# A change to a kernel

A Trainium2 kernel in Tile. Each change is traced through the code before it is run; then its result is given, and at the end why.

## The inputs

The reference program's inputs, by name, type and shape:

~~~text
x: float32 [4, 256, 256]
ctx_2048: float32 [4, 1601, 256]
pos_BxS2: int32 [4, 1601]
itok_BxS_4096_4607: int32 [4, 256]
mask_BxS2_bk0: bool [4, 1601]
L0_attn_qn_g: float32 [256]
L0_attn_qn_b: float32 [256]
L0_attn_kvn_g: float32 [256]
L0_attn_kvn_b: float32 [256]
L0_attn_Wq: float32 [256, 256]
L0_attn_bq: float32 [256]
L0_attn_Wkv: float32 [256, 512]
L0_attn_bkv: float32 [512]
L0_attn_Wo: float32 [256, 256]
L0_attn_bo: float32 [256]
L0_attn_ln_g: float32 [16]
L0_attn_ln_b: float32 [16]
L0_ffn_w_fc: float32 [1024, 256]
L0_ffn_w_proj: float32 [256, 1024]
L1_attn_norm_scale: float32 [256]
L1_attn_conv_w: float32 [256, 1, 4]
L1_attn_conv_b: float32 [256]
L1_attn_in_proj_w: float32 [768, 256]
L1_attn_dt_bias: float32 [256]
L1_attn_head_mix: float32 [16, 16]
L1_attn_out_proj_w: float32 [256, 256]
L1_xattn_Wq: float32 [2048, 256]
L1_xattn_Wk: float32 [512, 256]
L1_xattn_Wv: float32 [512, 256]
L1_xattn_Wo: float32 [256, 2048]
L1_xattn_q_norm_w: float32 [128]
L1_xattn_k_norm_w: float32 [128]
L1_ffn_w_gate: float32 [256, 8]
L1_ffn_wi_0: float32 [8, 256, 128]
L1_ffn_wi_1: float32 [8, 256, 128]
L1_ffn_wo: float32 [8, 128, 256]
~~~

## The kernel

This version passes the check below. Parts that the changes do not touch are left out, as marked.

~~~python
import math
from contextlib import ExitStack
import numpy as np
import concourse.bass as bass
import concourse.tile as tile
from concourse import mybir
from concourse._compat import with_exitstack
F32 = mybir.dt.float32
I32 = mybir.dt.int32
U8 = mybir.dt.uint8
BF16 = mybir.dt.bfloat16
AF = mybir.ActivationFunctionType
ALU = mybir.AluOpType
AX = mybir.AxisListType
PSUM = bass.MemoryType.PSUM
P = 128
B, S, D = 4, 256, 256
S2 = 1601
S2P = 1664
NC2 = 13
NKEY = S + S2
NCH = 15
NS = 12
H0, HD0 = 16, 16
NKV, REP, HD1 = 4, 4, 128
FF = 1024
NA = 3
NDB = 3
LAG = 6
NE, ME = 8, 128
NEG = -1.0e30
SCALE1 = float(np.float32(1.0) / np.sqrt(HD1).astype(np.float32))
QCLIP = 128.0 - 1e-6
PI_LO = 3.1415925
ROUND = 12582912.0
TWO_PI = (6.28125, 1.9340515e-3, 1.2556275e-6)
def _constants():
    f = np.float32
    p = np.arange(P)
    c = {}
    c["ident"] = np.eye(P, dtype=f)
    c["ones"] = np.ones((P, P), f)
    c["tri"] = np.where(p[None, :] <= p[:, None], 0.0, NEG).astype(f)
    c["hmask"] = (p[:, None] // HD0 == np.arange(8)[None, :]).astype(f)
    def interleaved(ang):
        cos, sin = np.cos(ang.astype(np.float64)), np.sin(ang.astype(np.float64))
        return np.repeat(cos, 2, 1), np.stack([-sin, sin], -1).reshape(len(ang), -1)
    def halves(ang):
        cos, sin = np.cos(ang.astype(np.float64)), np.sin(ang.astype(np.float64))
        return np.concatenate([cos, cos], 1), np.concatenate([-sin, sin], 1)
    t = np.arange(S, dtype=f)[:, None]
    freq0 = (np.arange(0, HD0, 2, dtype=f) / f(HD0)) * np.log(f(30000.0))
    freq1 = f(1.0) / f(10000.0) ** (np.arange(0, 16, 2, dtype=f) / f(16))
    for n, (cc, ss) in (("r0", interleaved(t * freq0[None])), ("r1", halves(t * freq1[None]))):
        for m, a in (("c", cc), ("s", ss)):
            c[n + m] = a.astype(f).reshape(2, P, 16).transpose(1, 0, 2).reshape(P, 32)
    freq2 = 1.0 / 10000.0 ** (np.arange(0, HD1, 2) / HD1)
    c["invf"] = np.broadcast_to(freq2.astype(f)[None], (P, 64))
    ch = p // 32
    same = ch[:, None] == ch[None, :]
    c["cum"] = (same & (p[:, None] <= p[None, :])).astype(f)
    c["first"] = (same & (p[:, None] % 32 == 0)).astype(f)
    last = p % 32 == 31
    k8 = np.arange(8)
    selc = [(last[:, None] & (4 * j + ch[:, None] <= k8[None])) for j in range(2)]
    sell = [(last[:, None] & (4 * j + ch[:, None] == k8[None])) for j in range(2)]
    c["selcum"] = np.stack(selc, 1).astype(f).reshape(P, 16)
    c["sellast"] = np.stack(sell, 1).astype(f).reshape(P, 16)
    c["selstab"] = np.broadcast_to((p == 31)[:, None], (P, 8)).astype(f)
    sx = np.zeros((P, 8), f)
    sx[:8] = k8[:, None] < k8[None]
    c["strict8"] = sx
    ex = np.zeros((P, 2, P), f)
    for j in range(2):
        ex[:8, j] = k8[:, None] == 4 * j + ch[None]
    c["expand"] = ex.reshape(P, 2 * P)
    c["dmask"] = (p[:, None] % 16 == np.arange(16)[None]).astype(f)
    c["iota8"] = np.broadcast_to((k8 - 8.0)[None], (P, 8)).astype(f)
    at, off = {}, 0
    for n, a in c.items():
        at[n] = (off, a.shape[1])
        off += a.shape[1]
    return np.ascontiguousarray(np.concatenate(list(c.values()), 1), dtype=f), at
_COLS = ("qg", "qb", "kg", "kb", "ns", "cb", "w0", "w1", "w2", "w3")
_ROWS = {"bqkv": (0, 768), "bo": (768, 256), "dtb": (1024, 256), "qnw": (1280, 128), "knw": (1408, 128)}
NROW = 1536
@with_exitstack
def decoder_kernel(ctx: ExitStack, tc: tile.TileContext, at, t, out):
    nc = tc.nc
    V, A, G, T = nc.vector, nc.scalar, nc.gpsimd, nc.tensor
    const = ctx.enter_context(tc.tile_pool(name="const", bufs=1))
    small = ctx.enter_context(tc.tile_pool(name="small", bufs=2))
    wk = ctx.enter_context(tc.tile_pool(name="wk", bufs=1))
    front = ExitStack()
    fr = front.enter_context(tc.tile_pool(name="fr", bufs=1))
    psum_of = ExitStack()
    ps = psum_of.enter_context(tc.tile_pool(name="ps", bufs=1, space=PSUM))
    ones = [4]
    count = [0]
    def uid():
        count[0] += 1
        return count[0]
    def p1(name):
        return ps.tile([P, 512], F32, tag="one", name=name, bufs=ones[0])
    def p2(name):
        return ps.tile([P, 1024], F32, tag="two", name=name, bufs=2)
    def fa(b, name, dt=F32):
        return fr.tile([P, 512], dt, tag=f"a{b}", name=name, bufs=NA)
    def fb(b, name):
        return fr.tile([P, 1024], F32, tag=f"b{b}", name=name, bufs=4)
    def db(name):
        return wk.tile([P, 1024], F32, tag="db", name=name, bufs=NDB)
    def sm(shape, tag, name, bufs=2, dt=F32):
        return small.tile(shape, dt, tag=tag, name=name, bufs=bufs)
    xs = []
    for b in range(B):
        xb = const.tile([P, 2, D], F32, tag=f"x{b}", name=f"x{b}")
        nc.sync.dma_start(out=xb, in_=t["x"][b].rearrange("(j p) d -> p j d", p=P))
        xs.append(xb)
    n_const = t["consts"].shape[1]
    cst = const.tile([P, n_const], F32, tag="cst", name="cst")
    nc.sync.dma_start(out=cst, in_=t["consts"])
    def cc(name):
        o, n = at[name]
        return cst[:, o : o + n]
    ident = cc("ident")
    cols = const.tile([P, 22], F32, tag="cols", name="cols")
    nc.sync.dma_start(out=cols, in_=t["cols"])
    def col(name, c):
        k = 2 * _COLS.index(name) + c
        return cols[:, k : k + 1]
    lng, lnb = cols[:, 20:21], cols[:, 21:22]
    qln = const.tile([P, 2], F32, tag="qln", name="qln")
    V.tensor_scalar(qln, cols[:, 20:22], 1.0 / math.sqrt(HD0), None, ALU.mult)
    nhalf = const.tile([P, 4], F32, tag="nhalf", name="nhalf")
    V.memset(nhalf, -0.5)
    hpi = const.tile([P, 1], F32, tag="hpi", name="hpi")
    V.memset(hpi, math.pi / 2)
    def row(r, name):
        o, n = _ROWS[name]
        nc.scalar.dma_start(out=r[:, 0:n], in_=t["rows"][:, o : o + n].to_broadcast([P, n]))
        return r[:, 0:n]
    qnw, knw = (row(const.tile([P, HD1], F32, tag=n, name=n), n) for n in ("qnw", "knw"))
    def weight(w, name, k0, k1, n0, n1, eng=None):
        c, n = (k1 - k0) // P, n1 - n0
        w = w[:, 0 : c * n].rearrange("p (c n) -> p c n", c=c)
        (eng or nc.sync).dma_start(out=w, in_=t[name][k0:k1, n0:n1].rearrange("(c p) n -> p c n", p=P))
        return w
    def moments(xb, nm):
        mv = sm([P, 2, 2], "mv", f"mv_{nm}")
        for j in range(2):
            st = sm([P, 6], "bnst", f"st_{nm}{j}")
            V.bn_stats(st, xb[:, j, :])
            V.bn_aggr(mv[:, j, :], st)
        return mv
    def rsqrt(v, eps, nm, n=2):
        e = sm([P, n], f"rse{n}", f"rse_{nm}")
        V.tensor_scalar(e, v, eps, 1e-30, ALU.add, ALU.max)
        r = sm([P, n], f"rsr{n}", f"rsr_{nm}")
        G.tensor_tensor(r, e, nhalf[:, :n], ALU.pow)
        return r
    def newton(v, nm, n):
        r = sm([P, n], f"nr{n}", f"nr_{nm}")
        ri = r.bitcast(I32)
        V.tensor_scalar(ri, v.bitcast(I32), 1, None, ALU.logical_shift_right)
        V.tensor_scalar(ri, ri, -1.0, float(0x5F3759DF), ALU.mult, ALU.add)
        q = sm([P, n], f"nq{n}", f"nq_{nm}")
        for _ in range(3):
            V.tensor_mul(q, r, r)
            V.scalar_tensor_tensor(q, v, -0.5, q, ALU.mult, ALU.mult)
            V.scalar_tensor_tensor(r, q, 1.5, r, ALU.add, ALU.mult)
        return r
    def twice_normed(mv, eps2, nm):
        arg = sm([P, 4], "arg", f"arg_{nm}")
        V.tensor_scalar(arg[:, 0:2], mv[:, :, 1], 1.0 + eps2, 1e-5 * eps2, ALU.mult, ALU.add)
        V.tensor_scalar(arg[:, 2:4], mv[:, :, 1], 1e-5, None, ALU.add)
        return rsqrt(arg, 0.0, nm, n=4)
    def centred(xh, xb, mv, r):
        xh = xh.rearrange("p (j d) -> p j d", j=2)
        nm = sm([P, 2], "nmr", f"nmr{uid()}", 4)
        V.scalar_tensor_tensor(nm, mv[:, :, 0], -1.0, r[:, 0:2], ALU.mult, ALU.mult)
        for j in range(2):
            A.activation(xh[:, j, :], xb[:, j, :], AF.Identity, bias=nm[:, j : j + 1], scale=r[:, j : j + 1])
        return xh
    def to_features(xh, nm):
        tp = p1(f"tp_{nm}")
        for c in range(2):
            for j in range(2):
                T.transpose(tp[:, c * 256 + j * P : c * 256 + (j + 1) * P], xh[:, j, c * P : (c + 1) * P], ident)
        return tp
    def fw(name, k, n0, n1, eng):
        w = fr.tile([P, (k // P) * (n1 - n0)], F32, tag=f"{name}{n0}", name=f"{name}{n0}")
        return weight(w, name, 0, k, n0, n1, eng)
    wqkv = fw("wqkv", D, 0, 768, nc.sync)
    bqkv, bo, dtb = (row(fr.tile([P, _ROWS[n][1]], F32, tag=n, name=n), n) for n in ("bqkv", "bo", "dtb"))
    wo0 = fw("wo0", D, 0, D, nc.sync)
    wfc = fw("wfc", D, 0, FF, nc.scalar)
    wpj = fw("wpj", FF, 0, D, nc.scalar)
    win = fw("win", D, 0, 768, nc.scalar)
    wout = fw("wout", D, 0, D, nc.scalar)
    identb = fr.tile([P, P], BF16, tag="identb", name="identb")
    G.tensor_copy(identb, ident)
    trib = fr.tile([P, 2, P], BF16, tag="trib", name="trib")
    G.memset(trib[:, 0, :], 0.0)
    G.tensor_copy(trib[:, 1, :], cc("tri"))
    gam = []
    kron = fr.tile([P, 2, 256], F32, tag="kron", name="kron")
    def shared_weights():
        for w in (wfc, wpj):
            nm = f"g{len(gam)}"
            w2 = w.rearrange("p c n -> p (c n)")
            part = sm([P, 1], "gpart", f"part{nm}")
            V.tensor_reduce(part, w2, AX.X, ALU.add, apply_absolute_value=True)
            pg = p1(f"pg{nm}")
            T.matmul(pg[:, 0:1], lhsT=cc("ones"), rhs=part, start=True, stop=True)
            gw = fr.tile([P, 1], F32, tag=nm, name=nm)
            V.tensor_scalar(gw, pg[:, 0:1], 1.0 / (FF * D), None, ALU.mult)
            hi = sm([P, 1], "ghi", f"hi{nm}")
            V.tensor_scalar(hi, gw, 1e-6, 0.5, ALU.add, ALU.mult)
            lo = sm([P, 1], "glo", f"lo{nm}")
            V.tensor_scalar(lo, hi, -1.0, None, ALU.mult)
            gam.append(gw)
            yield
            for i in range(2):
                wi = w2[:, i * 1024 : (i + 1) * 1024]
                neg = db(f"neg{nm}{i}")
                V.tensor_scalar(neg, wi, lo, None, ALU.is_lt)
                V.scalar_tensor_tensor(wi, wi, hi, neg, ALU.is_gt, ALU.subtract)
                yield
        hmr = fr.tile([P, 2, 16], F32, tag="hmr", name="hmr")
        nc.scalar.dma_start(out=hmr, in_=t["hmrep"])
        for c in range(2):
            V.tensor_mul(
                kron[:, c, :].rearrange("p (m d) -> p m d", d=16), hmr[:, c, :, None].to_broadcast([P, 16, 16]),
                cc("dmask")[:, None, :].to_broadcast([P, 16, 16]),
            )
        yield
    def self_attention(b):
# ... lines 239 to 245 left out
        yield
        xh = centred(fa(b, f"xh{b}"), xb, mv, rr)
        nrm = sm([P, 2], "nrm", f"nrm{b}")
        V.scalar_tensor_tensor(nrm, var, math.sqrt(D) * HD0 ** -0.25, rr[:, 2:4], ALU.mult, ALU.mult)
        n2 = sm([P, 2], "n2", f"n2{b}")
        V.tensor_mul(n2, nrm, nrm)
        V.tensor_scalar(n2, n2, 1.0 / HD0, None, ALU.mult)
        G.tensor_tensor(xb, xb, bo[:, None, :].to_broadcast([P, 2, D]), ALU.add)
        yield
        tp = to_features(xh, f"sa{b}")
        xx = fb(b, f"xqkv{b}").rearrange("p (e c t) -> p e c t", e=2, c=2)
        for c in range(2):
            V.tensor_scalar(xx[:, 0, c, :], tp[:, c * 256 : c * 256 + 256], col("qg", c), col("qb", c), ALU.mult, ALU.add)
        for c in range(2):
            A.activation(xx[:, 1, c, :], tp[:, c * 256 : c * 256 + 256], AF.Identity, bias=col("kb", c), scale=col("kg", c))
        yield
        qk = fb(b, f"qk{b}").rearrange("p (j n) -> p j n", j=2)
        for j in range(2):
            js = slice(j * P, (j + 1) * P)
            pq = p1(f"pq{b}{j}")
            for e in range(2):
                for c in range(2):
                    T.matmul(
                        pq[:, e * 256 : e * 256 + 256], lhsT=xx[:, e, c, js], rhs=wqkv[:, c, e * 256 : e * 256 + 256],
                        start=c == 0, stop=c == 1,
                    )
            V.tensor_add(qk[:, j, :], pq, bqkv[:, 0:512])
            yield
        v = fa(b, f"v{b}").rearrange("p (j d) -> p j d", j=2)
        pv = p1(f"pv{b}")
        for j in range(2):
            for c in range(2):
                T.matmul(
                    pv[:, j * 256 : j * 256 + 256], lhsT=xx[:, 1, c, j * P : (j + 1) * P], rhs=wqkv[:, c, 512:768],
                    start=c == 0, stop=c == 1,
                )
        V.tensor_add(v, pv.rearrange("p (j d) -> p j d", j=2), bqkv[:, None, 512:768].to_broadcast([P, 2, D]))
        hd = [P, 2, 32, HD0]
        q4 = qk.rearrange("p j (h d) -> p j h d", d=HD0)
        t1 = fb(b, f"t1{b}")
        t14 = t1.rearrange("p (j h d) -> p j h d", j=2, d=HD0)
        t2 = fb(b, f"t2{b}")
        rc = cc("r0c").rearrange("p (j d) -> p j d", j=2)
        rs = cc("r0s").rearrange("p (j d two) -> p j d two", j=2, two=2)
        for j in range(2):
            V.tensor_mul(t14[:, j], q4[:, j], rc[:, j, None, :].to_broadcast([P, 32, HD0]))
            q5 = qk[:, j, :].rearrange("p (h d two) -> p h d two", d=8, two=2)
            t25 = t2[:, j * 512 : j * 512 + 512].rearrange("p (h d two) -> p h d two", d=8, two=2)
            for e in range(2):
                G.tensor_tensor(t25[:, :, :, e], q5[:, :, :, 1 - e], rs[:, j, None, :, e].to_broadcast([P, 32, 8]), ALU.mult)
        yield
        V.tensor_add(t1, t1, t2)
        t13 = t1.rearrange("p (h d) -> p h d", d=HD0)
        mean = sm([P, 64], "hmean", f"hm{b}")
        V.tensor_reduce(mean, t13, AX.X, ALU.add)
        V.tensor_scalar(mean, mean, 1.0 / HD0, None, ALU.mult)
        V.tensor_sub(t13, t13, mean[:, :, None].to_broadcast([P, 64, HD0]))
        yield
        A.activation(t2, t1, AF.Square)
        ss = sm([P, 2, 32], "hss", f"hss{b}")
        V.tensor_reduce(ss, t2.rearrange("p (j h d) -> p j h d", j=2, d=HD0), AX.X, ALU.add)
        for j in range(2):
            V.tensor_scalar(ss[:, j, :], ss[:, j, :], n2[:, j : j + 1], 1e-5, ALU.mult, ALU.add)
        fac = newton(ss.rearrange("p j h -> p (j h)"), f"hf{b}", 64).rearrange("p (j h) -> p j h", j=2)
        for j in range(2):
            V.tensor_scalar(fac[:, j, :], fac[:, j, :], nrm[:, j : j + 1], None, ALU.mult)
        yield
        V.tensor_mul(t14, t14, fac[:, :, :, None].to_broadcast(hd))
        qkn = t1.rearrange("p (j n) -> p j n", j=2)
        yield
        tq = to_features(qkn[:, :, 0:256], f"q{b}")
        qT = fa(b, f"qT{b}")
        V.tensor_scalar(qT, tq, qln[:, 0:1], qln[:, 1:2], ALU.mult, ALU.add)
        tk = to_features(qkn[:, :, 256:512], f"k{b}")
        kT = fa(b, f"kT{b}")
        A.activation(kT, tk, AF.Identity, bias=lnb, scale=lng)
        kT = kT.rearrange("p (c t) -> p c t", c=2)
        qT = qT.rearrange("p (c t) -> p c t", c=2)
        a = fb(b, f"a{b}")[:, 0:512].rearrange("p (j d) -> p j d", j=2)
        yield
        for g in range(4):
            c, h0 = g // 2, 4 * (g % 2)
            qm = fb(b, f"qm{b}{g}").rearrange("p (h t) -> p h t", h=4)
            G.tensor_tensor(
                qm, qT[:, c, None, :].to_broadcast([P, 4, S]), cc("hmask")[:, h0 : h0 + 4, None].to_broadcast([P, 4, S]), ALU.mult
            )
            yield
            for j in range(2):
                js = slice(j * P, (j + 1) * P)
                nk = P * (j + 1)
                sc = p2(f"sc{b}{j}{g}")
                s3 = sc[:, 0 : 4 * nk].rearrange("p (h k) -> p h k", h=4)
                per = 512 // nk
                for i in range(0, 4, per):
                    mask = trib[:, None, 1 - j : 2, :].to_broadcast([P, per, j + 1, P]).rearrange("p h i k -> p h (i k)")
                    T.matmul(s3[:, i : i + per, :], lhsT=identb, rhs=mask, start=True, stop=False)
                    for hh in range(i, i + per):
                        T.matmul(
                            s3[:, hh, :], lhsT=qm[:, hh, js], rhs=kT[:, c, 0:nk], start=False, stop=hh == i + per - 1,
                        )
                mx = sm([P, 4], "mx4", f"mx{b}{j}{g}", 4)
                V.tensor_reduce(mx, s3, AX.X, ALU.max, negate=True)
                yield
                e = fb(b, f"sm{b}{j}{g}").rearrange("p (h k) -> p h k", h=4)
                sums = sm([P, 4], "sums", f"sum{b}{j}{g}", 4)
                for hh in range(4):
                    A.activation(
                        e[:, hh, 0:nk], s3[:, hh, :], AF.Exp, bias=mx[:, hh : hh + 1],
                        accum_out=sums[:, hh : hh + 1],
                    )
                V.reciprocal(sums, sums)
                yield
                pT = fb(b, f"pT{b}{j}{g}").rearrange("p (k n) -> p k n", k=2)
                for kc in range(j + 1):
                    tp = p1(f"tpp{b}{j}{g}{kc}")
                    for hh in range(4):
                        T.transpose(tp[:, hh * P : (hh + 1) * P], e[:, hh, kc * P : (kc + 1) * P], ident)
                    A.copy(pT[:, kc, :], tp)
                yield
                po = p1(f"po{b}{j}{g}")
                for hh in range(4):
                    hs = slice((4 * g + hh) * 16, (4 * g + hh + 1) * 16)
                    for kc in range(j + 1):
                        T.matmul(
                            po[:, hh * 16 : hh * 16 + 16], lhsT=pT[:, kc, hh * P : (hh + 1) * P], rhs=v[:, kc, hs],
                            start=kc == 0, stop=kc == j,
                        )
                V.tensor_mul(
                    a[:, j, g * 64 : g * 64 + 64].rearrange("p (h d) -> p h d", d=16),
                    po[:, 0:64].rearrange("p (h d) -> p h d", d=16), sums[:, :, None].to_broadcast([P, 4, 16]),
                )
                yield
        ta = to_features(a, f"a{b}")
        aT = fb(b, f"aT{b}")[:, 0:512].rearrange("p (c t) -> p c t", c=2)
        A.copy(aT.rearrange("p c t -> p (c t)"), ta)
        yield
        pw = p1(f"pw{b}")
        for j in range(2):
            for c in range(2):
                T.matmul(
                    pw[:, j * 256 : j * 256 + 256], lhsT=aT[:, c, j * P : (j + 1) * P], rhs=wo0[:, c, :], start=c == 0, stop=c == 1
                )
        xf = xb.rearrange("p j d -> p (j d)")
        V.tensor_add(xf, xf, pw)
        yield
    def memory_attention(b):
        xb = xs[b]
        last = S2 - 12 * P
        mk = sm([NC2, P], "mk", f"mk{b}", 1, U8)
        V.memset(mk, 0.0)
        nc.sync.dma_start(out=mk[0:12, :], in_=t["mask"][b, 0 : 12 * P].rearrange("(c p) -> c p", p=P))
        nc.sync.dma_start(out=mk[12:13, 0:last], in_=t["mask"][b : b + 1, 12 * P : S2])
        mf = sm([NC2, P], "mf", f"mf{b}", 1)
        V.tensor_scalar(mf, mk, -1.0, -NEG, ALU.add, ALU.mult)
        cnt = sm([NC2, 1], "cnt", f"cnt{b}", 1)
        V.tensor_reduce(cnt, mk, AX.X, ALU.max)
        pm = p1(f"xpm{b}")
        T.transpose(pm[:, 0:NC2], mf, ident[0:NC2, 0:NC2])
        T.matmul(pm[:, 64:65], lhsT=cc("ones")[0:NC2, :], rhs=cnt, start=True, stop=True)
        mb = sm([P, NC2], "mb", f"mb{b}")
        V.tensor_copy(mb, pm[:, 0:NC2])
# ... lines 407 to 410 left out
        yield
        xh = centred(fa(b, f"xxh{b}"), xb, mv, r1)
        tp = to_features(xh, f"xa{b}")
        hT = fa(b, f"hT{b}")
        A.copy(hT, tp)
        hT = hT.rearrange("p (c t) -> p c t", c=2)
        yield
        ss = []
        for i in range(4):
            n = 4 if i < 3 else 1
            r = P if i < 3 else last
            w = 512 if i < 3 else last
            cT = db(f"xcT{b}{i}")[:, 0 : 2 * w].rearrange("p (c n) -> p c n", c=2)
            nc.sync.dma_start(out=cT, in_=t["ctxT"][b][:, i * 512 : i * 512 + w].rearrange("(c p) n -> p c n", p=P))
            sc = p2(f"xsc{b}{i}").rearrange("p (k q) -> p k q", k=4)
            for k in range(n):
                for c in range(2):
                    T.matmul(sc[0:r, k, :], lhsT=cT[:, c, k * P : k * P + r], rhs=hT[:, c, :], start=c == 0, stop=c == 1)
            s = fb(b, f"xs{b}{i}").rearrange("p (k q) -> p k q", k=4) if i < 3 else fa(b, f"xs{b}{i}")[:, None, 0:S]
            for k in range(n):
                A.activation(s[0:r, k, :], sc[0:r, k, :], AF.Identity, bias=mb[0:r, 4 * i + k : 4 * i + k + 1])
            ss.append(s)
            yield
        acc = fb(b, f"xacc{b}").rearrange("p (k q) -> p k q", k=4)
        V.tensor_tensor(acc, ss[0], ss[1], ALU.max)
        V.tensor_tensor(acc, acc, ss[2], ALU.max)
        V.tensor_tensor(acc[0:last, 0, :], acc[0:last, 0, :], ss[3][0:last, 0, :], ALU.max)
        V.tensor_tensor(acc[:, 0:2, :], acc[:, 0:2, :], acc[:, 2:4, :], ALU.max)
        V.tensor_tensor(acc[:, 0, :], acc[:, 0, :], acc[:, 1, :], ALU.max)
# ... lines 440 to 462 left out
        po = p1(f"xpo{b}")
# ... lines 464 to 487 left out
    def quantised(xn, nm):
        g = sm([P, 1], "qg", f"qg{nm}")
        V.tensor_reduce(g, xn, AX.X, ALU.max, apply_absolute_value=True)
        V.tensor_scalar(g, g, QCLIP / 128.0, None, ALU.mult)
        ng = sm([P, 1], "qng", f"qng{nm}")
        V.tensor_scalar(ng, g, -1.0, None, ALU.mult)
        V.tensor_scalar(xn, xn, g, ng, ALU.min, ALU.max)
# ... lines 495 to 503 left out
        tp = to_features(xh, f"ff{b}")
# ... lines 505 to 508 left out
        hs = []
# ... lines 510 to 563 left out
        tp = to_features(xh, f"ss{b}")
# ... lines 565 to 593 left out
        A.activation(gate, pgt, AF.Tanh, scale=0.5)
# ... lines 595 to 599 left out
        pf = p2(f"pf{b}").rearrange("p (j n) -> p j n", j=2)
# ... lines 601 to 616 left out
        A.activation(dt, dt, AF.Ln, bias=1.0)
# ... lines 618 to 622 left out
        T.matmul(pc, lhsT=cc("cum"), rhs=dtf, start=True, stop=True)
# ... lines 624 to 627 left out
        T.matmul(p0, lhsT=cc("first"), rhs=dtf, start=True, stop=True)
        e, ls = el[:, 0:512], el[:, 512:1024]
        V.tensor_add(ls, lg, p0)
        A.activation(e, ls, AF.Exp, scale=-1.0)
# ... lines 632 to 634 left out
        T.matmul(pu, lhsT=cc("cum"), rhs=e, start=True, stop=True)
# ... lines 636 to 655 left out
        A.activation(en, ncd, AF.Exp, scale=-1.0)
# ... lines 657 to 692 left out
    def ea(name):
        return s5["wb"].tile([P, 512], F32, tag="ea", name=name, bufs=4)
    def experts(b):
        xb = xs[b]
        wgt = sm([P, 2, NE], "wgt", f"wgt{b}", 1)
# ... lines 698 to 706 left out
        tp = to_features(xh, f"mo{b}")
# ... lines 708 to 737 left out
        V.tensor_scalar(w1, w2, 1.0, None, ALU.add)
        V.reciprocal(w1, w1)
        V.tensor_scalar(w1, w1, 0.5, None, ALU.mult)
        V.tensor_mul(w2, w2, w1)
        gts = sm(s8, "gts", f"gts{b}", 1)
        V.tensor_mul(gts, hots[0], w1[:, :, None].to_broadcast(s8))
        V.tensor_mul(hots[1], hots[1], w2[:, :, None].to_broadcast(s8))
        V.tensor_add(gts, gts, hots[1])
        yield
        for e2 in range(0, NE, 2):
            wi = db(f"wi{b}{e2}").rearrange("p (i c n) -> p i c n", i=2, c=2)
            for i, name in enumerate(("wi0", "wi1")):
                nc.sync.dma_start(
                    out=wi[:, i], in_=t[name][:, e2 * ME : (e2 + 2) * ME].rearrange("(c p) n -> p c n", p=P)
                )
            we = weight(s5["wb"].tile([P, 512], F32, tag="we", name=f"we{b}{e2}", bufs=2), "woe", e2 * ME, (e2 + 2) * ME, 0, D)
            for f in range(2):
# ... lines 755 to 762 left out
                it = ea(f"it{b}{e}")[:, 0:256]
                A.activation(it, ph[:, 0:256], AF.Tanh, scale=0.5)
                V.scalar_tensor_tensor(it, it, 1.0, ph[:, 0:256], ALU.add, ALU.mult)
                V.tensor_mul(it, it, ph[:, 256:512])
                yield
                pe = p1(f"mpe{b}{e}")
                for j in range(2):
                    T.matmul(pe[:, j * 256 : j * 256 + 256], lhsT=it[:, j * P : (j + 1) * P], rhs=we[:, f, :], start=True, stop=True)
                for j in range(2):
                    V.scalar_tensor_tensor(
                        xb[:, j, :], pe[:, j * 256 : j * 256 + 256], gts[:, j, e : e + 1], xb[:, j, :], ALU.mult, ALU.add
                    )
                yield
        nc.sync.dma_start(out=out[b].rearrange("(j p) d -> p j d", p=P), in_=xb)
        yield
    def before(b):
        for stage in (self_attention, memory_attention, feed_forward, recurrence):
            yield from stage(b)
    s5 = {}
    def s_tile(name):
        return s5["wb"].tile([P, 2, 512], F32, tag="s", name=name, bufs=NS)
    def run(gen):
        for _ in gen:
            pass
    bt = {}
    gt = {}
    NPAIR = 8
    LAST = NKEY - 14 * P
    def angles(b):
        d = bt.setdefault(b, {})
        pi = wk.tile([P, NCH], I32, tag="pi", name=f"pi{b}")
        nc.sync.dma_start(out=pi, in_=t["pos"][b])
        pf = wk.tile([P, NCH], F32, tag="pf", name=f"pf{b}")
        V.tensor_copy(pf, pi)
        sh = [P, NCH, 64]
        ang, sn = (
            (s5["wb"].tile([P, 960], F32, tag=n, name=f"{n}{b}") if s5 else fb(B - 1, f"{n}{b}"))[:, 0 : NCH * 64].rearrange(
                "p (a b) -> p a b", a=NCH
            )
            for n in ("ang", "sn")
        )
        V.tensor_mul(ang, pf[:, :, None].to_broadcast(sh), cc("invf")[:, None, :].to_broadcast(sh))
        yield
        V.tensor_scalar(sn, ang, 1.0 / (2 * math.pi), ROUND, ALU.mult, ALU.add)
        yield
        V.tensor_scalar(sn, sn, ROUND, None, ALU.subtract)
        yield
        for c in TWO_PI:
            V.scalar_tensor_tensor(ang, sn, -c, ang, ALU.mult, ALU.add)
            yield
        V.tensor_scalar(ang, ang, PI_LO, -PI_LO, ALU.min, ALU.max)
        yield
        A.activation(sn, ang, AF.Sin)
        A.activation(ang, ang, AF.Abs)
        A.activation(ang, ang, AF.Sin, bias=hpi, scale=-1.0)
        d["angles"] = (ang, sn)
        yield
    def tables(b, only="kq"):
        d = bt[b]
        ang, sn = d["angles"]
        for nm, n, w in (("k", NCH, knw), ("q", 2, qnw)):
            if nm not in only:
                continue
            tb = [P, n, 64]
            ctab = wk.tile([P, n, HD1], F32, tag=f"c{nm}", name=f"ctab{nm}{b}")
            stab = wk.tile([P, n, HD1], F32, tag=f"s{nm}", name=f"stab{nm}{b}")
            wlo, whi = w[:, None, 0:64].to_broadcast(tb), w[:, None, 64:128].to_broadcast(tb)
            d[nm] = (ctab, stab)
            V.tensor_mul(ctab[:, :, 0:64], ang[:, 0:n, :], wlo)
# ... lines 832 to 836 left out
    def normed_tokens(b):
        mv = moments(xs[b], f"xb{b}")
        r1 = rsqrt(mv[:, :, 1], 1e-5, f"xb{b}")
        bt[b]["centred"] = lambda: centred(s5["wb"].tile([P, 512], F32, tag="xh", name=f"bxh{b}"), xs[b], mv, r1)
    def token_features(b):
        tp = to_features(bt[b]["xh"], f"xb{b}")
        yT = s5["wb"].tile([P, 2, S], F32, tag="yT", name=f"yTb{b}")
        A.copy(yT.rearrange("p c t -> p (c t)"), tp)
        bt[b]["yT"] = yT
    def rope_tiles(nm):
        place, deep = (s5["wb"], 4) if s5 else (fr, 1)
        sq = place.tile([P, 4, HD1], F32, tag="sqr", name=f"sq{nm}")
        r = place.tile([P, 4, HD1], F32, tag="rope", name=f"rope{nm}", bufs=deep)
        u = place.tile([P, 4, HD1], F32, tag="ropu", name=f"ropu{nm}", bufs=min(deep, 2))
        return sq, r, u
    def rotate(src, ctab, stab, sq, r, u):
        A.activation(sq, src, AF.Square)
        V.tensor_mul(r, src, ctab)
        V.tensor_mul(u[:, :, 0:64], src[:, :, 64:128], stab[:, :, 0:64])
        V.tensor_mul(u[:, :, 64:128], src[:, :, 0:64], stab[:, :, 64:128])
    def factor(sq, r, u, n, nm, mean, eps, rn):
        G.tensor_tensor(r[:, 0:n, :], r[:, 0:n, :], u[:, 0:n, :], ALU.add)
        ss = sm([P, 4], "ss4", f"ss{nm}", 4)
        V.tensor_reduce(ss[:, 0:n], sq[:, 0:n, :], AX.X, ALU.add)
        V.tensor_scalar(ss[:, 0:n], ss[:, 0:n], mean, eps, ALU.mult, ALU.add)
        G.tensor_tensor(rn, ss[:, 0:n], nhalf[:, 0:n], ALU.pow)
    def normed(r, rn, n):
        for q in range(n):
            A.activation(r[:, q, :], r[:, q, :], AF.Copy, scale=rn[:, q : q + 1])
    def tiles(b, g):
        if (b, g) not in gt:
            gt[b, g] = {
                "kT": (s5["wb"] if g % 2 else wk).tile([P, NKEY], F32, tag="kT", name=f"kTb{b}{g}"),
                "v": (s5["wb"] if g % 2 else wk).tile([P, NCH, HD1], F32, tag="v", name=f"vb{b}{g}"),
                "kn": sm([P, NCH], f"kn{g % 2}", f"kn{b}{g}", 1),
                "wkv": weight(
                    wk.tile([P, 512], F32, tag="wkv", name=f"wkv{b}{g}", bufs=2), "wkv1", 0, D, g * 256, (g + 1) * 256
                ),
            }
        return gt[b, g]
    def prep_q(b, g, j):
        d, e = bt[b], tiles(b, g)
        if j == 0:
            e["wq"] = weight(
                s5["wb"].tile([P, 1024], F32, tag="wq", name=f"wq{b}{g}", bufs=2), "wq1", 0, D, g * 512, (g + 1) * 512
            )
            e["qT"] = s5["wb"].tile([P, 4, S], F32, tag="qT", name=f"qTb{b}{g}", bufs=2)
        nm = f"q{b}{g}{j}"
# ... lines 885 to 895 left out
        tp = p1(f"tp{nm}")
# ... lines 897 to 899 left out
    def load_wo(b, g):
        w = s5["wb"].tile([P, 1024], F32, tag="wo", name=f"wo{b}{g}", bufs=2)
        gt[b, g]["wo"] = weight(w, "wo1", g * 512, (g + 1) * 512, 0, D)
    def prep_kv(b, g, i):
        d, e = bt[b], tiles(b, g)
        nm = f"k{b}{g}{i}"
        n = min(4, NCH - 4 * i)
        k0 = max(0, 4 * i - 2)
# ... lines 908 to 925 left out
        tp = p1(f"tp{nm}")
# ... lines 927 to 960 left out
    class Pair:
        def __init__(self, b, g, h):
            self.b, self.g, self.h, self.nm = b, g, h, f"{b}{g}{h}"
            self.s = []
            self.rows = [P] * (NPAIR - 1) + [LAST]
            self.wide = [2] * (NPAIR - 1) + [1]
        def score(self, c):
# ... lines 968 to 972 left out
            if c == 0:
                self.acc = s5["wb"].tile([P, 512], F32, tag="acc", name=f"acc{self.nm}")
# ... lines 975 to 983 left out
        def maximum(self):
            nm, acc = self.nm, self.acc
            tm = p1(f"tm{nm}")
            for i in range(4):
                T.transpose(tm[:, i * P : (i + 1) * P], acc[:, i * P : (i + 1) * P], ident)
            mq = sm([P, 4], "mq", f"mq{nm}")
            V.tensor_reduce(mq, tm.rearrange("p (i k) -> p i k", i=4), AX.X, ALU.max)
            yield
            self.bc = ps.tile([P, 512], F32, tag="bc", name=f"bc{nm}")
            for i in range(4):
                T.transpose(self.bc[:, i * P : (i + 1) * P], mq[:, i : i + 1].to_broadcast([P, P]), ident)
        def exponential(self, c):
            n, w, s = self.rows[c], self.wide[c], self.s[c]
            V.tensor_tensor(
                s[0:n, 0:w, :], s[0:n, 0:w, :], self.bc[0:n, None, :].to_broadcast([n, w, 512]), ALU.subtract
            )
            A.activation(s[0:n, 0:w, :], s[0:n, 0:w, :], AF.Exp)
            if c == 1:
                self.sum = s5["wb"].tile([P, 2, 512], F32, tag="sum", name=f"sum{self.nm}")
                G.tensor_tensor(self.sum, self.s[0], s, ALU.add)
            elif c > 1:
                G.tensor_tensor(self.sum[0:n, 0:w, :], self.sum[0:n, 0:w, :], s[0:n, 0:w, :], ALU.add)
        def weigh(self, c):
            e = gt[self.b, self.g]
            if c == 0:
                self.po = ps.tile([P, 512], F32, tag="po", name=f"bpo{self.nm}")
            n = self.rows[c]
            for i in range(self.wide[c]):
                k = 2 * c + i
                T.matmul(self.po, lhsT=e["v"][0:n, k, :], rhs=self.s[c][0:n, i, :], start=k == 0, stop=k == NCH - 1)
        def finish(self):
            b, g, nm = self.b, self.g, self.nm
            e, su = gt[b, g], self.sum
            G.tensor_tensor(su[:, 0, :], su[:, 0, :], su[:, 1, :], ALU.add)
            aT = s5["wb"].tile([P, 512], F32, tag="aT", name=f"aT{nm}", bufs=3)
            e[self.h] = aT
            A.copy(aT, self.po)
            yield
            ts = p1(f"ts{nm}")
            for i in range(4):
                T.transpose(ts[:, i * P : (i + 1) * P], su[:, 0, i * P : (i + 1) * P], ident)
            rs = sm([P, 4], "rs", f"rs{nm}")
            V.tensor_reduce(rs, ts.rearrange("p (i k) -> p i k", i=4), AX.X, ALU.add)
            V.reciprocal(rs, rs)
            yield
            rb = p1(f"rb{nm}")
            for i in range(4):
                T.transpose(rb[:, i * P : (i + 1) * P], rs[:, i : i + 1].to_broadcast([P, P]), ident)
            V.tensor_mul(aT, aT, rb)
            yield
# ... lines 1034 to 1039 left out
                            pw[:, j * 256 : j * 256 + 256], lhsT=e[h - h % 2][:, o : o + P], rhs=e["wo"][:, h, :],
                            start=h == 0, stop=h == 3,
                        )
                xf = xs[b].rearrange("p j d -> p (j d)")
                V.tensor_add(xf, xf, pw)
    side = before_head(0, 0)
    said = None
    tern = shared_weights()
    gens = [before(b) for b in range(B)]
    alive, tick = B, 0
    while alive:
        alive = 0
        for b, gen in enumerate(gens):
            if tick < LAG * b or next(gen, run) is not run:
                alive += 1
        if tick > 2:
            next(tern, None)
        if tick > 24 and tick % 4 == 0 and said != "context":
            said = next(side)
        tick += 1
    front.close()
    psum_of.close()
    s5["wb"] = ctx.enter_context(tc.tile_pool(name="wb", bufs=1))
    ps = ctx.enter_context(tc.tile_pool(name="ps5", bufs=1, space=PSUM))
    ones[0] = 6
    run(side)
    heads = [(b, g) for b in range(B) for g in range(NKV)]
    pairs = [Pair(b, g, h) for b, g in heads for h in (0, 2)]
    QA, KA, HB, HC = (3, 7), (11, 13, 15, 17), 3, 6
    DE, DW = 10, 11
    places, taken = {}, set()
    STEPS = NPAIR * len(pairs) + DW + 5
    def put(place, gen, last=False, bank=False):
        while bank and place in taken:
            place += 1
        if bank:
            taken.add(place)
        places.setdefault(place, []).append((gen, last))
        return place
    def loader(b, g):
        load_wo(b, g)
        yield
    def tokens(b):
        normed_tokens(b)
        yield
        bt[b]["xh"] = bt[b]["centred"]()
        yield
        token_features(b)
        yield
    for n, pair in enumerate(pairs):
        e = NPAIR * n + NPAIR - 1
        gen = pair.maximum()
        put(2 * e + 3, gen, bank=True)
        put(2 * e + 4, gen, True)
        e += DW
        gen = pair.finish()
        put(2 * e + 1, gen)
        put(2 * e + 4, gen, bank=True)
        put(2 * e + 7, gen, pair.h == 0, bank=True)
        if pair.h:
            put(2 * e + 10, gen, True, bank=True)
    for k, (b, g) in enumerate(heads):
        base = 32 * (k - 1)
        if k:
            if g == 0:
# ... lines 1105 to 1107 left out
                gen = tokens(b)
                for i, o in enumerate((-8, -6, -3)):
                    put(base + o, gen, i == 2, i == 2)
                for o, n in ((-5, "q"), (-3, "q"), (7, "k"), (11, "k")):
                    gen = tables(b, n) if o in (-5, 7) else gen
                    put(base + o, gen, o in (-3, 11))
            for f, when in ((prep_q, QA), (prep_kv, KA)):
                for i, o in enumerate(when):
                    gen = f(b, g, i)
                    spot = put(base + 2 * o, gen, bank=f is prep_q)
# ... lines 1118 to 1127 left out
    def others(place):
        for gen, last in places.pop(place, ()):
            if last:
                run(gen)
            else:
                next(gen)
# ... lines 1134 to 1147 left out
def kernel(**inputs):
# ... lines 1149 to 1151 left out
    consts, at = _constants()
# ... lines 1153 to 1158 left out
    def two(a):
        return a.reshape(2, P).T
    conv = i["L1_attn_conv_w"].reshape(D, 4)
    cols = [
        two(i["L0_attn_qn_g"]), two(i["L0_attn_qn_b"]), two(i["L0_attn_kvn_g"]), two(i["L0_attn_kvn_b"]),
        two(i["L1_attn_norm_scale"]), two(i["L1_attn_conv_b"]), *(two(conv[:, k]) for k in range(4)),
        np.tile(i["L0_attn_ln_g"], 8)[:, None], np.tile(i["L0_attn_ln_b"], 8)[:, None],
# ... lines 1166 to 1197 left out
    for name, a in arrays.items():
        a = np.ascontiguousarray(a)
        feed[f"in_{name}"] = a
        aps[name] = nc.dram_tensor(f"in_{name}", a.shape, mybir.dt.from_np(a.dtype), kind="ExternalInput").ap()
    out = nc.dram_tensor("out", (B, S, D), F32, kind="ExternalOutput").ap()
# ... lines 1203 to 1207 left out
~~~

## The check

Each version is built for the chip and then run in the instruction-level simulator with its race detector on. The run must end, and the outputs must be finite and agree with the reference within bounds. A version can fail by a data race, a semaphore race, a deadlock, NaN or inf, wrong values, a read of memory that it has not written, or a refusal by the build. The simulator fills memory that was never written with NaN and refuses most reads of bytes that still belong to an earlier tile. Tile gives a tile its slot at its first write; tiles of one tag take their slots in the order in which the code first writes them, while other ready work may be reordered; a deadlock over slots is found when the kernel is built.

## Change 1, to the kernel above

~~~diff
--- before.py
+++ after.py
@@ -41,7 +41,7 @@
     c["ident"] = np.eye(P, dtype=f)
     c["ones"] = np.ones((P, P), f)
     c["tri"] = np.where(p[None, :] <= p[:, None], 0.0, NEG).astype(f)
-    c["hmask"] = (p[:, None] // HD0 == np.arange(8)[None, :]).astype(f)
+    c["par"] = (p[:, None] // HD0 % 2 == np.arange(2)[None, :]).astype(f)
     def interleaved(ang):
         cos, sin = np.cos(ang.astype(np.float64)), np.sin(ang.astype(np.float64))
         return np.repeat(cos, 2, 1), np.stack([-sin, sin], -1).reshape(len(ang), -1)
@@ -130,8 +130,9 @@
         k = 2 * _COLS.index(name) + c
         return cols[:, k : k + 1]
     lng, lnb = cols[:, 20:21], cols[:, 21:22]
-    qln = const.tile([P, 2], F32, tag="qln", name="qln")
-    V.tensor_scalar(qln, cols[:, 20:22], 1.0 / math.sqrt(HD0), None, ALU.mult)
+    qln = const.tile([P, 2, 2], F32, tag="qln", name="qln")
+    for e in range(2):
+        V.tensor_scalar(qln[:, e, :], cols[:, 20:22], 1.0 / math.sqrt(HD0), cc("par")[:, e : e + 1], ALU.mult, ALU.mult)
     nhalf = const.tile([P, 4], F32, tag="nhalf", name="nhalf")
     V.memset(nhalf, -0.5)
     hpi = const.tile([P, 1], F32, tag="hpi", name="hpi")
@@ -200,9 +201,8 @@
     wout = fw("wout", D, 0, D, nc.scalar)
     identb = fr.tile([P, P], BF16, tag="identb", name="identb")
     G.tensor_copy(identb, ident)
-    trib = fr.tile([P, 2, P], BF16, tag="trib", name="trib")
-    G.memset(trib[:, 0, :], 0.0)
-    G.tensor_copy(trib[:, 1, :], cc("tri"))
+    trib = fr.tile([P, P], BF16, tag="trib", name="trib")
+    G.tensor_copy(trib, cc("tri"))
     gam = []
     kron = fr.tile([P, 2, 256], F32, tag="kron", name="kron")
     def shared_weights():
@@ -314,66 +314,83 @@
         qkn = t1.rearrange("p (j n) -> p j n", j=2)
         yield
         tq = to_features(qkn[:, :, 0:256], f"q{b}")
-        qT = fa(b, f"qT{b}")
-        V.tensor_scalar(qT, tq, qln[:, 0:1], qln[:, 1:2], ALU.mult, ALU.add)
+        qm = fb(b, f"qm{b}").rearrange("p (e n) -> p e n", e=2)
+        V.tensor_scalar(qm[:, 0, :], tq, qln[:, 0, 0:1], qln[:, 0, 1:2], ALU.mult, ALU.add)
+        A.activation(qm[:, 1, :], tq, AF.Identity, bias=qln[:, 1, 1:2], scale=qln[:, 1, 0:1])
         tk = to_features(qkn[:, :, 256:512], f"k{b}")
         kT = fa(b, f"kT{b}")
         A.activation(kT, tk, AF.Identity, bias=lnb, scale=lng)
         kT = kT.rearrange("p (c t) -> p c t", c=2)
-        qT = qT.rearrange("p (c t) -> p c t", c=2)
-        a = fb(b, f"a{b}")[:, 0:512].rearrange("p (j d) -> p j d", j=2)
-        yield
-        for g in range(4):
-            c, h0 = g // 2, 4 * (g % 2)
-            qm = fb(b, f"qm{b}{g}").rearrange("p (h t) -> p h t", h=4)
-            G.tensor_tensor(
-                qm, qT[:, c, None, :].to_broadcast([P, 4, S]), cc("hmask")[:, h0 : h0 + 4, None].to_broadcast([P, 4, S]), ALU.mult
-            )
-            yield
-            for j in range(2):
-                js = slice(j * P, (j + 1) * P)
-                nk = P * (j + 1)
-                sc = p2(f"sc{b}{j}{g}")
-                s3 = sc[:, 0 : 4 * nk].rearrange("p (h k) -> p h k", h=4)
-                per = 512 // nk
-                for i in range(0, 4, per):
-                    mask = trib[:, None, 1 - j : 2, :].to_broadcast([P, per, j + 1, P]).rearrange("p h i k -> p h (i k)")
-                    T.matmul(s3[:, i : i + per, :], lhsT=identb, rhs=mask, start=True, stop=False)
-                    for hh in range(i, i + per):
+        a = fa(b, f"a{b}").rearrange("p (j d) -> p j d", j=2)
+        yield
+        for c in range(2):
+            for e in range(2):
+                nm = f"{b}{c}{e}"
+                mx = sm([P, 2, 4], "mx4", f"mx{nm}", 4)
+                sums = sm([P, 2, 4], "sums", f"sum{nm}", 4)
+                scs, es = [], []
+                for u in range(2):
+                    sc = p2(f"sc{nm}{u}").rearrange("p (h k) -> p h k", h=2)
+                    for h in range(2):
                         T.matmul(
-                            s3[:, hh, :], lhsT=qm[:, hh, js], rhs=kT[:, c, 0:nk], start=False, stop=hh == i + per - 1,
+                            sc[:, h, 0:512].rearrange("p (i k) -> p i k", i=4)[:, 0:3:2, :], lhsT=identb,
+                            rhs=trib[:, None, :].to_broadcast([P, 2, P]), start=True, stop=False,
                         )
-                mx = sm([P, 4], "mx4", f"mx{b}{j}{g}", 4)
-                V.tensor_reduce(mx, s3, AX.X, ALU.max, negate=True)
+                    scs.append(sc)
+                for u in range(2):
+                    for h in range(2):
+                        r = slice(32 * (2 * u + h), 32 * (2 * u + h + 1))
+                        q0 = c * 256
+                        T.matmul(scs[u][:, h, 0:128], lhsT=qm[r, e, q0 : q0 + P], rhs=kT[r, c, 0:P], start=False, stop=False)
+                        T.matmul(scs[u][:, h, 128:384], lhsT=qm[r, e, q0 + P : q0 + 256], rhs=kT[r, c, :], start=False, stop=True)
+                for u in range(2):
+                    V.tensor_reduce(mx[:, 0, 2 * u : 2 * u + 2], scs[u][:, :, 0:128], AX.X, ALU.max, negate=True)
+                    V.tensor_reduce(mx[:, 1, 2 * u : 2 * u + 2], scs[u][:, :, 128:384], AX.X, ALU.max, negate=True)
                 yield
-                e = fb(b, f"sm{b}{j}{g}").rearrange("p (h k) -> p h k", h=4)
-                sums = sm([P, 4], "sums", f"sum{b}{j}{g}", 4)
-                for hh in range(4):
-                    A.activation(
-                        e[:, hh, 0:nk], s3[:, hh, :], AF.Exp, bias=mx[:, hh : hh + 1],
-                        accum_out=sums[:, hh : hh + 1],
+                for u in range(2):
+                    ex = fb(b, f"sm{nm}{u}").rearrange("p (h k) -> p h k", h=2)
+                    for h in range(2):
+                        for j, k in enumerate((slice(0, 128), slice(128, 384))):
+                            i = 2 * u + h
+                            A.activation(
+                                ex[:, h, k], scs[u][:, h, k], AF.Exp, bias=mx[:, j, i : i + 1], accum_out=sums[:, j, i : i + 1]
+                            )
+                    es.append(ex)
+                V.reciprocal(sums.rearrange("p j h -> p (j h)"), sums.rearrange("p j h -> p (j h)"))
+                yield
+                pT = fb(b, f"pT{nm}").rearrange("p (h t) -> p h t", h=4)
+                pT1 = fa(b, f"pTl{nm}").rearrange("p (h t) -> p h t", h=4)
+                for u in range(2):
+                    tp = p1(f"tpp{nm}{u}")
+                    for h in range(2):
+                        for j in range(2):
+                            T.transpose(tp[:, (2 * h + j) * P : (2 * h + j + 1) * P], es[u][:, h, j * P : (j + 1) * P], ident)
+                    A.copy(pT[:, 2 * u : 2 * u + 2, :].rearrange("p h t -> p (h t)"), tp)
+                tp = p1(f"tpq{nm}")
+                for u in range(2):
+                    for h in range(2):
+                        T.transpose(tp[:, (2 * u + h) * P : (2 * u + h + 1) * P], es[u][:, h, 256:384], ident)
+                V.tensor_copy(pT1.rearrange("p h t -> p (h t)"), tp)
+                yield
+                po = p1(f"po{nm}")
+                for i in range(4):
+                    f = slice(c * P + 32 * i, c * P + 32 * i + 32)
+                    T.matmul(po[32 * i : 32 * i + 32, 0:256], lhsT=v[:, 0, f], rhs=pT[:, i, :], start=True, stop=False)
+                for i in range(4):
+                    f = slice(c * P + 32 * i, c * P + 32 * i + 32)
+                    T.matmul(po[32 * i : 32 * i + 32, 128:256], lhsT=v[:, 1, f], rhs=pT1[:, i, :], start=False, stop=True)
+                oT = fa(b, f"oT{nm}")[:, 0:256]
+                A.copy(oT, po[:, 0:256])
+                yield
+                tb = p1(f"tb{nm}")
+                for j in range(2):
+                    T.transpose(tb[:, j * P : (j + 1) * P], oT[:, j * P : (j + 1) * P], ident)
+                for j in range(2):
+                    V.tensor_mul(
+                        a[:, j, c * P : (c + 1) * P].rearrange("p (r e d) -> p r e d", e=2, d=16)[:, :, e, :],
+                        tb[:, j * P : (j + 1) * P].rearrange("p (r e d) -> p r e d", e=2, d=16)[:, :, e, :],
+                        sums[:, j, :, None].to_broadcast([P, 4, 16]),
                     )
-                V.reciprocal(sums, sums)
-                yield
-                pT = fb(b, f"pT{b}{j}{g}").rearrange("p (k n) -> p k n", k=2)
-                for kc in range(j + 1):
-                    tp = p1(f"tpp{b}{j}{g}{kc}")
-                    for hh in range(4):
-                        T.transpose(tp[:, hh * P : (hh + 1) * P], e[:, hh, kc * P : (kc + 1) * P], ident)
-                    A.copy(pT[:, kc, :], tp)
-                yield
-                po = p1(f"po{b}{j}{g}")
-                for hh in range(4):
-                    hs = slice((4 * g + hh) * 16, (4 * g + hh + 1) * 16)
-                    for kc in range(j + 1):
-                        T.matmul(
-                            po[:, hh * 16 : hh * 16 + 16], lhsT=pT[:, kc, hh * P : (hh + 1) * P], rhs=v[:, kc, hs],
-                            start=kc == 0, stop=kc == j,
-                        )
-                V.tensor_mul(
-                    a[:, j, g * 64 : g * 64 + 64].rearrange("p (h d) -> p h d", d=16),
-                    po[:, 0:64].rearrange("p (h d) -> p h d", d=16), sums[:, :, None].to_broadcast([P, 4, 16]),
-                )
                 yield
         ta = to_features(a, f"a{b}")
         aT = fb(b, f"aT{b}")[:, 0:512].rearrange("p (c t) -> p c t", c=2)
~~~

### Trace

1. Hunks in order.
 - Constants: `hmask` (8 columns) becomes `par` (2 columns).
 - `qln` goes from [P,2] to [P,2,2], scaled by `par` columns.
 - `trib` shrinks to [P,P] BF16, with no zero half.
 - Attention core: `qm` is one `fb` tile [P,2,512] written by VectorE and ScalarE from `tq`. `qT` is gone, and `a` moves from tag `b{b}` to tag `a{b}`.
 - The loop is now c, e in 2x2. Each trip uses two `p2` tiles, `mx`/`sums` of [P,2,4], two `sm` tiles and one `pT` in `b{b}`, and `pTl` and `oT` in `a{b}`. PSUM tiles `tpp` (twice), `tpq`, `po` and `tb` carry tag "one".

2. `par` and `qln`. `cc("par")[:, e : e + 1]` is a [P,1] F32 pointer beside an immediate. The constant array is sized by `t["consts"].shape[1]`, and offsets come from `at`, so two columns replace eight consistently. Partition 16m+d gets `par` 1 where m%2==e. `qm[:, e]` therefore equals the scaled normed q for parity e and zero (scale 0, bias 0) elsewhere. Whether a left-out line still names `hmask` cannot be seen; the only printed use is removed.

3. Score matmuls, first trip c=0, e=0. `r` for u=0,h=0 is partitions 0..31, holding heads 0 and 1. Head 1's rows of `qm` are zero, so the K=32 product gives head 0 alone. For u=1,h=1, `r` is 96..127, head 6. Both operands start at the same partition, one of 0/32/64/96, as the Trainium skill's TensorE page requires for row tiles.

4. Do different row tiles meet in one PSUM bank? A `p2` tile spans two banks and `sc[:, h, :]` is one full bank. The four row tiles go to (u,h) = (0,0),(0,1),(1,0),(1,1), four distinct banks. The preceding mask matmul uses all 128 rows, so it shares a row group with every small tile and cannot run beside one as an independent row tile. Tags "one" (4 banks) and "two" (2x2 banks) still total 8.

5. Does the mask miss columns, leaving accumulation onto old data? `[:, 0:3:2, :]` names blocks 0 and 2, columns 0..127 and 256..383, with `start=True`. By the skill's PSUM page this clears the bits of the whole bank and sets only the written columns. The j=0 scores add on 0..127. The j=1 scores to 128..384 overwrite on 128..255, where bits are clear, and add on 256..383. The triangle lies on both diagonal blocks. Columns 384..511 are never read. Values are right.

6. Softmax reads: `mx[:, 0, 2u:2u+2]` from 0:128 and `mx[:, 1, ...]` from 128:384; each of the 8 cells is written before its exp uses it as bias. The four exps per u fill all 8 cells of `sums` before the reciprocal.

7. Output matmuls: `po[32i:32i+32, 0:256]` is M=32 at column tile i, with `start=True` clearing its own quadrant only. The second set adds to 128:256 where bits are set. `pT[:, i, 0:128]` holds keys 0..127 for queries 0..127, and 128:256 the same keys for queries 128..255. `pT1` holds keys 128..255 for the later queries. `tb` returns rows to tokens, and the parity-e selection picks head 2r+e for `sums[:, j, r]`. The arithmetic holds.

8. Slots of tag `b{b}`, bufs=4. `qm` lives through all four trips; `sm` 0, `sm` 1 and `pT` fill the other three. The next trip's `sm` 0 follows the transposes that free the old one. A freed slot may be any, since slots come from a free pool; the former `a` lived in this tag across far more than four tiles. No cycle here.

9. Slots of tag `a{b}`: `fa` uses `bufs=NA`, with `NA = 3`, which the diff leaves alone. First writes in code order after `xh` are `v`, `kT`, `pTl` (c0e0), `oT` (c0e0), `a`, `pTl` (c0e1), `oT` (c0e1), and so on. Lifetimes:
 - `v` is read by `lhsT=v[:, 0, f]` and `v[:, 1, f]` in every trip, through c=1, e=1.
 - `kT` is read by `rhs=kT[r, c, ...]` in every trip, through c=1, e=1.
 - `a` is first written by the `V.tensor_mul` at the end of trip 1 and last read by `to_features(a, ...)` after trip 4.

10. Trip 1 by hand. `v`, `kT` and `pTl` fill the three slots once `xh` has gone. `oT` is written after the `po` matmuls, the last readers of `pTl`, so it takes that slot. `a` is first written after both `tb` transposes have read `oT`, so it takes that slot in turn. The late first write of `a` lets trip 1 finish. Held now: `v`, `kT`, `a`.

11. Trip 2 (c=0, e=1). `V.tensor_copy(pT1..., tp)` is the first write of `pTl` and needs a fourth slot. Could one of the three be released early? `v` is released only after this trip's and later trips' `po` matmuls, and this trip's second set has `rhs=pT1[:, i, :]`, so it waits for the tile that waits for the slot. `kT` is needed by the c=1 scores; even if those ran ahead, their completion would free `kT` only if both c=1 trips scored early.

12. Checking that escape. Scores of (1,0) and (1,1) need "two" slots, in order after (0,1). The (0,1) exps free its pair after writing its two `sm` tiles, and (1,0) can then score. Its exps need two `b{b}` slots. `qm` holds one, the `sm` pair of (0,1) two, and `pT` of (0,1) takes the fourth by order. The (0,1) `sm` tiles are freed only after the `tpq` transposes, which write PSUM, not `pT1`, so they can complete. The (1,0) exps may then run into those two slots, free their score pair and let (1,1) score, after which `kT` and `qm` have no more readers. Is such deep run-ahead available? The `mx` and `sums` tags have 4 slots shared by four batches. `tpq` of (0,1) occupies a "one" bank until the blocked copy, which leaves three, so that tag does not stop scores. This loosens step 11: `kT` might be freed by reordering within a batch, but only against the other generators' ordered claims on "two", "mx4" and "one".

13. Those claims: batches 1..3 run 6 ticks apart and block at the same point. Batch 0, once blocked, holds a "one" bank with its `tpq`, and `po` tiles follow in tag order. The blocked (0,1) `po` of batch 0 precedes later "one" tiles of all batches. Batch 1, at LAG 6, is only near its early stages, and its `tp` tiles claim "one" later than batch 0's `po`, `tb` and (1,0) `tpp`. Even if `kT` went, trip 2's `pTl` and `oT` would share that one slot. The escape thus needs the scheduler to hoist two whole later score stages past a stalled copy. VectorE's `mx` reductions must pass that copy too.

14. Weighing. Arithmetic, PSUM bits and row tiles close. The fault met first is slot exhaustion of tag `a{b}`: three slots, three tiles live across trips, and a fourth demanded in trip 2, with `v` waiting on that very tile. Only far-reaching reordering to release `kT` avoids it. The forecast is a slot deadlock found at the build.

Verdict before the run: it deadlocks (chance of passing: 12 in 100).

### Result

The version deadlocked.

~~~text
DeadlockException: Deadlock detected!
Tile wkv02_4111 (needed by I-4112, InstDMACopy from kernel.py::148) is waiting for a slot of tag 'wkv' of pool 'wk' (bufs=2); all of that tag's slots are held by wkv00_3011, wkv01_3692.
Tile pi2_5740 (needed by I-5741, InstDMACopy from kernel.py::811) is waiting for a slot of tag 'pi' of pool 'wk' (bufs=1); all of that tag's slots are held by pi1_3771.
Tile wgt1_8280 (needed by I-8281, InstDMACopy from kernel.py::715) is waiting for a slot of tag 'wgt' of pool 'small' (bufs=1); all of that tag's slots are held by wgt0_6079.
Tile pf1_3773 (needed by I-3774, InstTensorCopy from kernel.py::813) is waiting for a slot of tag 'pf' of pool 'wk' (bufs=1); all of that tag's slots are held by pf0_1140.
Tile mk2_1876 (needed by I-1877, InstMemset from kernel.py::412) is waiting for a slot of tag 'mk' of pool 'small' (bufs=1); all of that tag's slots are held by mk1_1597.
Tile mf1_1601 (needed by I-1602, InstTensorScalarPtr from kernel.py::416) is waiting for a slot of tag 'mf' of pool 'small' (bufs=1); all of that tag's slots are held by mf0_1281.
Tile cnt1_1603 (needed by I-1604, InstTensorReduce from kernel.py::418) is waiting for a slot of tag 'cnt' of pool 'small' (bufs=1); all of that tag's slots are held by cnt0_1283.
Tile xcT03_1553 (needed by I-1554, InstDMACopy from kernel.py::441) is waiting for a slot of tag 'db' of pool 'wk' (bufs=3); all of that tag's slots are held by xcT00_1403, xcT01_1461, xcT02_1513.
Tile pTl001_529 (needed by I-547, InstTensorCopy from kernel.py::373) is waiting for a slot of tag 'a0' of pool 'fr' (bufs=3); all of that tag's slots are held by a0_287, kT0_285, v0_177.
Tile sc0110_918 (needed by I-919, InstMatmult from kernel.py::335) is waiting for a slot of tag 'two' of pool 'ps' (bufs=2); all of that tag's slots are held by sc2000_794, sc2001_797.
If the tiles on a line above must be live at the same time, raise bufs= for their tag or give some of them another tag.
[cut]
~~~

## Trying a fix

Steps 9 to 11 found this fault. The message's `pTl001_529`, needed by I-547, is trip 2's `pTl`, and `a0_287`, `kT0_285`, `v0_177` hold tag `a0`, bufs=3. The message is cut. `a` needs another home: each trip's spent columns of `qm[:, 0, :]` cost no slot.

~~~diff
--- before.py
+++ after.py
@@ -322,5 +322,4 @@
         A.activation(kT, tk, AF.Identity, bias=lnb, scale=lng)
         kT = kT.rearrange("p (c t) -> p c t", c=2)
-        a = fa(b, f"a{b}").rearrange("p (j d) -> p j d", j=2)
         yield
         for c in range(2):
@@ -388,10 +387,12 @@
                 for j in range(2):
                     V.tensor_mul(
-                        a[:, j, c * P : (c + 1) * P].rearrange("p (r e d) -> p r e d", e=2, d=16)[:, :, e, :],
+                        qm[:, 0, c * 256 + j * P : c * 256 + (j + 1) * P].rearrange("p (r e d) -> p r e d", e=2, d=16)[:, :, e, :],
                         tb[:, j * P : (j + 1) * P].rearrange("p (r e d) -> p r e d", e=2, d=16)[:, :, e, :],
                         sums[:, j, :, None].to_broadcast([P, 4, 16]),
                     )
                 yield
-        ta = to_features(a, f"a{b}")
+        ta = p1(f"tp_a{b}")
+        for i in range(4):
+            T.transpose(ta[:, i * P : (i + 1) * P], qm[:, 0, i * P : (i + 1) * P], ident)
         aT = fb(b, f"aT{b}")[:, 0:512].rearrange("p (c t) -> p c t", c=2)
         A.copy(aT.rearrange("p c t -> p (c t)"), ta)
~~~

In the four trips tag `a{b}` now carries only `v`, `kT` and, in turn, `pTl` and `oT`: three slots suffice. Trip (c, 0) has scored with `qm[:, 0, c * 256 : c * 256 + 256]` before its products land there, and trip (c, 1) fills the other parity. `qm` now lives until `ta`, with two `sm` tiles and `pT` making four in `b{b}`. Batch 3 also shares that tag with `ang` and `sn`, and PSUM faults may still be hidden, so the outlook is good but not certain. Chance of passing: 80 in 100.

The patched version stopped with an error in the simulator.

~~~text
RuntimeError: I-307: start=False matmul into sc0000_300 accumulates into some of its elements and overwrites others (their has_written bits differ): an earlier matmul of the group wrote a different footprint
~~~

### A second try, on top of the first

The slot fault is gone: the version now builds and runs, and a fault that the deadlock hid shows. I-307 is a `start=False` matmul into `sc0000_300`, trip 1's first score tile. The mask matmul opens the bank over `[:, 0:3:2, :]`, columns 0..127 and 256..383. The first score matmul covers 0..127, all set. The second covers 128..383: its first 128 columns have clear bits and are overwritten, its last 128 are set and added to. That mixture is what the message refuses. The line that drops the zero half of `trib` brought it in. A repair must open one footprint over 0..383 before any score. A zero matmul with `start=True` does so, then the triangles add onto set bits. `po` already has this form: 0..255 opened, 128..255 added.

~~~diff
--- before.py
+++ after.py
@@ -202,6 +202,7 @@
     identb = fr.tile([P, P], BF16, tag="identb", name="identb")
     G.tensor_copy(identb, ident)
-    trib = fr.tile([P, P], BF16, tag="trib", name="trib")
-    G.tensor_copy(trib, cc("tri"))
+    trib = fr.tile([P, 2, P], BF16, tag="trib", name="trib")
+    G.memset(trib[:, 0, :], 0.0)
+    G.tensor_copy(trib[:, 1, :], cc("tri"))
     gam = []
     kron = fr.tile([P, 2, 256], F32, tag="kron", name="kron")
@@ -332,7 +333,11 @@
                     sc = p2(f"sc{nm}{u}").rearrange("p (h k) -> p h k", h=2)
                     for h in range(2):
+                        s3 = sc[:, h, 0:384].rearrange("p (i k) -> p i k", i=3)
                         T.matmul(
-                            sc[:, h, 0:512].rearrange("p (i k) -> p i k", i=4)[:, 0:3:2, :], lhsT=identb,
-                            rhs=trib[:, None, :].to_broadcast([P, 2, P]), start=True, stop=False,
+                            s3, lhsT=identb, rhs=trib[:, 0, None, :].to_broadcast([P, 3, P]), start=True, stop=False,
+                        )
+                        T.matmul(
+                            s3[:, 0:3:2, :], lhsT=identb, rhs=trib[:, 1, None, :].to_broadcast([P, 2, P]),
+                            start=False, stop=False,
                         )
                     scs.append(sc)
~~~

After the zero matmul all 384 columns of each bank have their bits set, so the triangles and both score matmuls purely add, and the added zeros leave the values alone. `trib` returns to its two halves of 256 bytes each, the size that the passing kernel held. No slot or bank is added. What remains is the first full run of the new attention: the row and column tiles, and the storage of products in `qm`, have not been proved yet. Chance of passing: 83 in 100.

The patched version passed the check.

The full run confirms both patches together; no run tested the first alone to its end, and the patched version was not run on a chip. Slot demand is cured at its source. The cost is a second mask matmul per bank, the loss of the smaller `trib`, and `qm` held until `ta`.

Three readings need correcting. "each trip's spent columns": trip (c, 1) writes where trip (c, 0) scored. "The line that drops the zero half of `trib` brought it in": the `[:, 0:3:2, :]` mask leaves the gap. "A repair must open one footprint over 0..383" is too strict: by the message's rule, cutting the second score matmul at column 256 would also do, since one part would only overwrite and the other only add.

## Why change 1 failed

The deciding rule is in the check's text: a slot is given at first write, and tiles of one tag are first written in code order. Before the change `pT` and `a` sat in `fb`, while `v`, `qT` and `kT` filled `fa`.

The second rule is the simulator's, as its message gives it: a `start=False` matmul like the second score matmul here may not add in some columns and overwrite in others. The Trainium skill's PSUM page lets the chip do so element by element. The second patch therefore only quiets the check: by that page the scores would be the same on the chip without it. The first patch is the one that cures the deadlock. The old mask covered all of `s3`.

On a chip. The build stops while the instructions are being ordered, so no program exists and nothing reaches a chip.

The trace in hindsight. The forecast of a slot deadlock was right, and steps 9 to 11 decided it.

Step 5 holds for the chip's rule but misses that the check refuses this matmul, whose columns differ in their bits. The first try's run showed this, so step 14's closing of the PSUM bits was too early for this check.

Step 12: "which leaves three" is false. `po001`'s first matmuls read `pT` and not `pT1`, so it takes a bank too, leaving two.

Step 13 has three errors. "The blocked (0,1) `po`" is false for the same reason; the blocked tile is `tb`. "Only near its early stages": six ticks behind batch 0's `tpq001` stage, batch 1 is at its first exps, and its q/k `tp` tiles come one tick before its first scores, three ticks before `po001`, not later. "Block at the same point" is likely false: `sc2000` is batch 2's first trip.

The result settles step 12's escape: the c=1, e=0 scores of batch 0 went ahead, `sc0110` did not.

To carry over. When tiles move to another tag in a loop, count those live across trips, starting each at its first write, then add what the second trip needs. If only early release of one holder could help, follow its last reader through the other tags it needs. To pass this check, though the chip's rule does not ask it, let each `start=False` matmul like the score matmuls here also find the same bit state in all the elements that it writes.
